# A change to a kernel

A Trainium2 kernel in raw Bass. Each change is traced through the code before it is run; then its result is given, and at the end why.

## The inputs

The reference program's inputs, by name, type and shape:

~~~text
x: float32 [16, 100, 512]
ctx_2048: float32 [16, 361, 512]
mask_BxS2_bk0: bool [16, 361]
g_xattn: float32 [1]
g_ffn: float32 [1]
L0_xattn_norm_w: float32 [512]
L0_xattn_wq: float32 [512, 512]
L0_xattn_wk: float32 [512, 512]
L0_xattn_wv: float32 [512, 512]
L0_xattn_wo: float32 [512, 512]
L0_xattn_wg: float32 [512, 512]
L0_ffn_gate_up_packed: int32 [2816, 64]
L0_ffn_gate_up_scales: float16 [4, 2816]
L0_ffn_down_packed: int32 [512, 176]
L0_ffn_down_scales: float16 [11, 512]
~~~

## The kernel

This version passes the check below. Parts that the changes do not touch are left out, as marked.

~~~python
from contextlib import ExitStack
import numpy as np
import concourse.bass as bass
from concourse import mybir
F32, F32R, BF16, F16 = mybir.dt.float32, mybir.dt.float32r, mybir.dt.bfloat16, mybir.dt.float16
I32, I16, U8 = mybir.dt.int32, mybir.dt.int16, mybir.dt.uint8
ALU = mybir.AluOpType
ACT = mybir.ActivationFunctionType
AXIS_X = mybir.AxisListType.X
B, L, D = 16, 100, 512
M = 361
HEADS, HD = 16, 32
KT = D // 128
NB = 4
GROUPS = B // NB
# ... lines 16 to 43 left out
def build(nc, x, ctx_tail, ctx_full, mask, mask_tail, g_xattn, g_ffn, norm_w, wq, wk, wv, wo, wg,
          packed, gu_scales, dn_scales, identity, shifts, x1_dram, gu_dram, dn_dram, out):
    es = ExitStack()
    with es:
# ... lines 48 to 150 left out
        bank = [es.enter_context(nc.psum_tensor(f"bank{i}", [128, 512], F32)) for i in range(8)]
# ... lines 152 to 175 left out
        s_pj, s_pjhi, s_pjlo = sem("projected"), sem("projection_hi"), sem("projection_lo")
# ... lines 177 to 181 left out
        s_gate, s_gated, s_x1 = sem("gate_ready"), sem("gated_ready"), sem("x1_ready")
        f_load, f_ctxhi, f_ctx, f_bias = sem("full_loaded"), sem("full_ctx_hi"), sem("full_ctx_split"), sem("full_bias")
        f_ln, f_pow, f_xn = sem("full_ln_chain"), sem("full_rstd"), sem("full_xn_ready")
        f_pj, f_pjhi, f_pjlo = sem("full_projected"), sem("full_projection_hi"), sem("full_projection_lo")
        f_sc, f_max, f_exp = sem("full_scores_ready"), sem("full_max_ready"), sem("full_exp_done")
        f_pt, f_pthi, f_ptlo = sem("full_probsT_ready"), sem("full_probsT_hi"), sem("full_probsT_lo")
        f_pv, f_inv, f_on = sem("full_attn_ready"), sem("full_inverse_ready"), sem("full_attn_normed")
        f_g, f_o, f_gate, f_gated, f_x1, f_st = (sem(f"full_{n}") for n in (
            "gate_projected", "out_projected", "gate_ready", "gated_ready", "x1_ready", "x1_stored"))
        s_apart = sem("waits_apart")
        s_pa = sem("full_path_done")
        s_stored = sem("x1_all_stored")
        s_words, s_dscale = [sem(f"words_loaded{s}") for s in range(2)], sem("down_scales_loaded")
        s_scale, s_scaleb, s_shifted = sem("scale_cut"), sem("scale_last_bit"), sem("codes_shifted")
        s_dec, s_left, s_kept = sem("piece_decoded"), sem("piece_left"), [sem(f"piece_kept{s}") for s in range(2)]
        s_unit = sem("gate_up_scales_cast")
        s_wgu, s_wdn = [sem(f"gate_up_weight{t}") for t in range(FT)], [sem(f"down_weight{c}") for c in range(FT)]
        s_xb = sem("x1_loaded")
        s_xr = [sem(f"x1_residual_loaded{s}") for s in range(2)]
        s_bln, s_bpow, s_mn = sem("ffn_ln_chain"), sem("ffn_rstd"), sem("mn_ready")
        s_mt, s_mthi, s_mtlo = sem("mT_ready"), sem("mT_hi"), sem("mT_lo")
        s_gu, s_ea, s_ed = sem("gate_up_ready"), sem("group_scaled_act"), sem("group_scaled_dve")
        s_gate_sum, s_up_sum = sem("gate_summed"), sem("up_summed")
        s_tg, s_sg, s_h, s_hhi, s_hlo = (sem(n) for n in ("tanh_gate", "silu_gate", "hidden_ready", "hidden_hi", "hidden_lo"))
        s_dn, s_sq, s_ms, s_rr, s_cy, s_yo = (sem(n) for n in ("down_chunk", "y_squared", "mean_square", "rrms_ready", "coef_ready", "out_ready"))
        s_out = [sem(f"out_stored{s}") for s in range(2)]
        block = es.enter_context(nc.Block())
        HI, LO = 0, 1
        def wait_apart(engine, semaphore, value):
            engine.wait_ge(semaphore, value)
            engine.sem_inc(s_apart, 1)
        STATS_AT, NORMED_AT, TURNED_AT = 6, {7: 0, 8: 1, 9: 2}, {8: 0, 9: 1, 10: 2}
        FIRST_AT = {11: 0, 12: 1, 13: 2, 14: 3, 15: 4}
        AT_LAST = ("H", 5, "T3", 6, "O0", "O1", 7, "O2", "O3", 8, 9, 10)
        STATS_BESIDE, NORM_BESIDE, TURN_BESIDE = (0, 1, 2), (3, 4, 5), (5, 7, 9)
        STATS_BESIDE_0, NORM_BESIDE_0, TURN_BESIDE_0 = (2, 3, 4), (5, 6, 7), (7, 8, 9)
        def beside_tile(j, t, of_first, of_others):
            tiles = of_others if j else of_first
            return [m for m, at in enumerate(tiles) if at == t and j + 1 < FGROUPS]
        def turned(j, m):
            return bank[(6, 7, 1)[m]] if j == 1 else bank[1]
        def banks_of(n):
            return (0, 2, 3) if n < 2 else (0, 2, 3, 4) if n < 8 else (0, 2, 3, 4, 5)
        PRODUCT_BANK, BEFORE, left_at = {}, {}, {}
        for n in range(FT * FGROUPS):
            for p in range(2 * KT):
                number = min(banks_of(n), key=lambda m: left_at.get(m, (-1, m)))
                PRODUCT_BANK[n, p], BEFORE[n, p] = number, left_at.get(number)
                left_at[number] = (n, p)
        def product_bank(j, t, i, k):
            return bank[PRODUCT_BANK[FT * j + t, KT * i + k]]
        def ring(first, count):
            return slice(first % RING, first % RING + count)
        def chunks_beside(j, t):
            chunks = [(n, c) for n in TILES_BESIDE[j] for c in range(FT)]
            per = len(TILES_BESIDE[j])
            return chunks[per * t:per * t + per]
        def tiles_done(j, t):
            if t == 0:
                j, t = j - 1, FT
            return [n for n, c in chunks_beside(j, t - 1) if c == FT - 1] if j > 0 else []
        def phase_barrier(engine):
            engine.sem_inc(s_pa, 1)
            engine.wait_ge(s_pa, 5)
        PASSES = ((HI, HI), (HI, LO), (LO, HI))
        def product(out_ap, lhs, rhs, tiles):
            last = None
            for t in range(tiles):
                for p, (a, b) in enumerate(PASSES):
                    last = nc.tensor.matmul(out_ap, lhs(a, t), rhs(b, t), start=t == 0 and p == 0,
                                            stop=t == tiles - 1 and p == 2)
            return last
        def product_lo_last(out_ap, lhs, rhs, tiles, wait_hi, wait_lo):
            wait_hi()
            for t in range(tiles):
                for p, a in enumerate((HI, LO)):
                    nc.tensor.matmul(out_ap, lhs(a, t), rhs(HI, t), start=t == 0 and p == 0, stop=False)
            last = None
            for t in range(tiles):
                wait_lo(t)
                last = nc.tensor.matmul(out_ap, lhs(HI, t), rhs(LO, t), start=False, stop=t == tiles - 1)
            return last
        HEAD = ["X0", "X1", "X2", "X3", "Q0", "K0"]
# ... lines 265 to 270 stand in the diff
            IN_STEPS += ([f"S{(i // HPG + 1) % HG}"] if i % HPG == SCORES_AT else []) + BESIDE[i % STEPS]
        USERS = IN_STEPS[IN_STEPS.index("X0"):] + IN_STEPS[:IN_STEPS.index("X0")]
        OF_LAST = [n for n in USERS if n[0] in "GTO" and n not in IN_STEPS[:IN_STEPS.index("X0")] and n != "T0"]
        OF_LAST += [n for n in ("S2", "S3") if n not in IN_STEPS[:IN_STEPS.index("X0")]]
        CYCLE = [n for n in USERS if n[0] != "S"]
        SPLIT_JOBS = [n for n in CYCLE if n[0] in "XQKABT"]
        NORM_AT = {6: (0, 1), 7: (2, 3)}
        CTX_AT = {9: (0, 1), 10: (2, 3)}
        MASK_AT = 11
        STAGES = [(q, stage) for q in range(len(KINDS)) for stage in range(5 if KINDS[q] == "d" else 4)]
        DECODE_AT = {((LOOP_FROM + n // 2) % STEPS, 1): STAGES[n:n + 2] for n in range(0, len(STAGES), 2)}
        CONTEXT_AT = 13
        FIRST_CYCLE = HEAD + [n for n in CYCLE if n not in OF_LAST and n not in HEAD]
        LAST_CYCLE = [n for n in CYCLE if n in OF_LAST]
        SPLIT_OF_LAST = sum(n[0] == "T" for n in OF_LAST)
        def order(c):
            return {0: FIRST_CYCLE, GROUPS: LAST_CYCLE}.get(c, CYCLE) if isinstance(c, int) else CYCLE
        BANK_OF = dict(G0=0, Q3=2, G1=1, K3=0, X0=3, T1=2, G2=1, X1=0, G3=1, X2=0, X3=2, K0=1, Q0=0, T2=2, A0=1, A1=0, A2=2,
# ... lines 289 to 295 stand in the diff
            if c == GROUPS:
                return [n for n in USERS if n in OF_LAST]
            return HEAD + ["S0"] + [n for n in USERS if n not in OF_LAST and n not in HEAD and n != "S0"]
        def bank_of(c, name):
            return ({0: BANK_OF_FIRST, GROUPS - 1: BANK_OF_THIRD, GROUPS: BANK_OF_LAST}.get(c, BANK_OF) if isinstance(c, int) else BANK_OF)[name]
        def job_bank(c, name):
            return bank[bank_of(c, name)]
        def split_count(c, name):
            if isinstance(c, int) and c in (0, GROUPS):
                before = len(SPLIT_JOBS) * c - SPLIT_OF_LAST if c else 0
                return before + [n for n in order(c) if n in SPLIT_JOBS].index(name) + 1
            return len(SPLIT_JOBS) * c - SPLIT_OF_LAST + SPLIT_JOBS.index(name) + 1
        def owner(c, name):
            return c - 1 if name in OF_LAST else c
        def exists(c, name):
            return not isinstance(c, int) or (1 <= c if name in OF_LAST else 0 <= c < GROUPS)
        def before_in_bank(c, name, number):
            while True:
                at = users(c).index(name) if name else len(users(c))
                for other in reversed(users(c)[:at]):
                    if number in range(2, 6) if other[0] == "S" else bank_of(c, other) == number:
                        return c, other
                c, name = c - 1, None
# ... lines 319 to 325 stand in the diff
            return [(g, i)] if not isinstance(g, int) or g < GROUPS else []
        def scores_at(g, i):
            if i % HPG != SCORES_AT:
                return []
            g, hg = (g, i // HPG + 1) if i // HPG + 1 < HG else (g + 1, 0)
            return [(g, hg)] if not isinstance(g, int) or g < GROUPS else []
        def last_step(g, i):
            return (g, i - 1) if i else (g - 1, STEPS - 1)
        def value_cols(name, vh, rows, blk):
            c, half = int(name[1]), "AB".index(name[0])
            cols = slice(HPG * 2 * VW * half, HPG * 2 * VW * (half + 1))
            return vb[vh][rows, c, blk, cols].rearrange("p (h w) -> p h w", w=VW)[:, :, 0:HD]
        def tails_do(engine):
            engine.wait_ge(s_setup, SETUP)
            return engine.value_load(tailsdo[0:1, 0:1], min_val=0, max_val=1)
        FULL_JOBS = [f"V{c}" for c in range(CHUNKS)] + ["X"] + [f"{k}{hg}" for hg in range(HG) for k in "KQT"]
        def full_count(b, name):
            return len(FULL_JOBS) * b + FULL_JOBS.index(name) + 1
        SETUP = 8
        PV_LOW = 256
        FJ, FO = bank[0], bank[1]
        @block.sync
        def _(sp):
            sp.dma_start(gates[:, 0:1], g_xattn.unsqueeze(0).broadcast_to([128, 1])).then_inc(s_gates, 16)
            sp.dma_start(gates[:, 1:2], g_ffn.unsqueeze(0).broadcast_to([128, 1])).then_inc(s_gates, 16)
            sp.dma_start(maskall[:, :], mask).then_inc(s_mask, 16)
            for b in range(NB):
                sp.dma_start(xn[:, b, :], x[b]).then_inc(s_x[b], 16)
            sp.dma_start(ident[:, :], identity).then_inc(s_ident, 16)
            sp.dma_start(normw[:, :], norm_w).then_inc(s_normw, 16)
            def load_weight(name, w):
                sp.dma_start(raw[name][:, :, :], w.rearrange("(k p) n -> p k n", p=128)).then_inc(s_w[name], 16)
            def load_tail_mask(g):
                sp.dma_start(mraw[:, :], mask_tail[bass.ds(g, 1), :].broadcast_to([128, KC])).then_inc(s_mraw, 16)
            def load_columns(name, w, cols, loaded):
                sp.dma_start(raw[name][:, :, cols], w.rearrange("(k p) n -> p k n", p=128)[:, :, cols]).then_inc(loaded, 16)
            load_columns("wq", wq, FIRST, s_w["wq"])
            sp.dma_start(ctx_raw[:, :, :], ctx_tail[0]).then_inc(s_ctx, 16)
            load_columns("wk", wk, FIRST, s_w["wk"])
            sp.dma_start(mraw[:, :], mask_tail[0:1, :].broadcast_to([128, KC])).then_inc(s_mraw, 16)
            load_weight("wv", wv)
            load_columns("wq", wq, OTHERS, s_others["wq"])
            load_columns("wk", wk, OTHERS, s_others["wk"])
            load_weight("wg", wg)
            load_weight("wo", wo)
            sp.dma_start(shift[:, :], shifts).then_inc(s_shift, 16)
            sp.dma_start(scale16[:, :], gu_scales).then_inc(s_scales, 16)
            def load_residual(g, b):
                sp.dma_start(xa[:, b % 2, :], x[bass.ds(NB * g + b, 1)].rearrange("o t d -> (o t) d")).then_inc(s_xa[b % 2], 16)
            def load_tokens(g, b):
                sp.wait_ge(s_pj, split_count(g, f"X{b}"))
                sp.dma_start(xn[:, b, :], x[bass.ds(NB * (g + 1) + b, 1)].rearrange("o t d -> (o t) d")).then_inc(s_x[b], 16)
            def load_context(g):
                wait_apart(sp, s_ctxlo, KT * (g + 1))
                sp.dma_start(ctx_raw[:, :, :], ctx_tail[bass.ds(g + 1, 1)].rearrange("o p k c -> (o p) k c")).then_inc(s_ctx, 16)
                wait_apart(sp, s_mb, g + 1)
                load_tail_mask(g + 1)
            def load_next(g):
                for b in range(NB):
                    load_tokens(g, b)
                load_context(g)
            def output(g, b, last=False):
                sp.wait_ge(s_x1, NB * g + b + 1)
                sp.dma_start(x1_dram[bass.ds(NB * g + b, 1)].rearrange("o t d -> (o t) d"), gate[b][:, :])\
                  .then_inc(s_x1st[b], 16)
                if b + 2 < NB:
                    load_residual(g, b + 2)
                elif not last:
                    load_residual(g + 1, b - 2)
            def load_piece(g, q):
                sp.dma_start(words[q % 2][:, :], packed[bass.ds(len(KINDS) * g + q, 1), :, :].broadcast_to([4, 32, D]))\
                  .then_inc(s_words[q % 2], 16)
            def load_scales(g, d):
                sp.dma_start(scale[:, :], dn_scales[bass.ds(KINDS.count("d") * g + d, 1), :].broadcast_to([128, 2 * D]))\
                  .then_inc(s_dscale, 16)
            def keep(g, q, r):
                sp.wait_ge(s_left, LEFT[-1] * g + LEFT[q] + r + 1)
                if KINDS[q] == "u":
                    to = gu_dram[bass.ds(KINDS.count("u") * g + KINDS[:q].count("u"), 1), :, :]
                else:
# ... lines 406 to 447 left out
            def cycle(g, last=False):
                for i in range(LOOP_FROM, LOOP_FROM + STEPS):
# ... lines 450 to 453 left out
                    for name in BESIDE[i]:
# ... lines 455 to 460 left out
                    elif i == CONTEXT_AT:
                        sp.wait_ge(s_pj, split_count(GROUPS - 1, "X3"))
# ... lines 463 to 486 left out
            with sp.If(tails_do(sp)):
# ... lines 488 to 497 left out
                sp.wait_ge(s_pj, split_count(GROUPS - 1, "B2"))
                load_gate_up(range(0, 4))
                sp.wait_ge(s_pj, split_count(GROUPS - 1, "Q3"))
                load_gate_up(range(4, 5))
                sp.wait_ge(s_pj, split_count(GROUPS - 1, "K3"))
# ... lines 503 to 522 left out
            with sp.Else():
                sp.wait_ge(s_pjlo, len(HEAD))
# ... lines 525 to 546 left out
        def _(pool):
            nc.gpsimd.memset(halfpow[:, :], -0.5).then_inc(s_pconst, 1)
            nc.gpsimd.memset(ones[:, :], 1.0).then_inc(s_pconst, 1)
            def mask_bias(g):
                wait_apart(pool, s_mraw, 16 * (g + 1))
                if not isinstance(g, int) or g:
# ... lines 553 to 569 left out
            def step(g, i, last=False):
                if not isinstance(g, int) or g or i:
# ... lines 572 to 651 left out
            with pool.If(tails_do(pool)):
                for i in range(LOOP_FROM):
# ... lines 654 to 656 left out
                with pool.Fori(0, GROUPS - 1) as g:
                    for i in range(LOOP_FROM, STEPS):
                        step(g, i)
                    for i in range(LOOP_FROM):
                        step(g + 1, i)
                for i in range(LOOP_FROM, STEPS):
                    step(GROUPS - 1, i, True)
                for part_of in AT_LAST:
                    if part_of == "H":
                        attn_norm(GROUPS - 1, STEPS - 1)
                    elif isinstance(part_of, int):
# ... lines 668 to 682 left out
        def _(act):
# ... lines 684 to 691 left out
            def ctx_hi(g, k):
                if k == 0:
                    act.wait_ge(s_ctx, 16 * (g + 1))
                    if not isinstance(g, int) or g:
                        act.wait_ge(s_pj, split_count(g - 1, "K3"))
                nc.scalar.activation(ctxT[HI][:, k, :], ctx_raw[:, k, :], ACT.Copy).then_inc(s_ctxhi, 1)
            def job_hi(c, name):
                n = int(name[1])
                src = job_bank(c, name)
                if name[0] == "G":
                    act.wait_ge(s_g, NB * owner(c, name) + n + 1)
                    if not isinstance(owner(c, name), int) or owner(c, name):
                        act.wait_ge(s_x1st[n], 16 * owner(c, name) + 16)
                    nc.scalar.activation(gate[n][:, :], src[0:L, :], ACT.Tanh, scale=0.5).then_inc(s_gate, 1)
                    return
                act.wait_ge(s_pj, split_count(c, name))
# ... lines 708 to 722 left out
            def exp_step(g, i):
                n = STEPS * g + i
                act.wait_ge(s_max, n + 1)
                if not isinstance(n, int) or n >= 2:
# ... lines 727 to 731 left out
            def probsT_hi(g, i):
                n = STEPS * g + i
                act.wait_ge(s_pt, n + 1)
                if not isinstance(n, int) or n >= 2:
# ... lines 736 to 738 left out
            def attn_low(g, i):
                n = STEPS * g + i
                act.wait_ge(s_pv, n + 1)
                if not isinstance(n, int) or n:
                    act.wait_ge(s_pvsum, n)
                nc.scalar.activation(pv_low[:, :], PV[0:L, PV_LOW:PV_LOW + NB * VW], ACT.Copy).then_inc(s_pvlow, 1)
            def step(g, i, last=False):
                probsT_hi(g, i)
                if not isinstance(g, int) or g or i:
# ... lines 748 to 860 left out
            with act.If(tails_do(act)):
# ... lines 862 to 867 left out
                for i in range(LOOP_FROM):
# ... lines 869 to 871 left out
                with act.Fori(0, GROUPS - 1) as g:
                    for i in range(LOOP_FROM, STEPS):
                        step(g, i)
                    for i in range(LOOP_FROM):
                        step(g + 1, i)
                for i in range(LOOP_FROM, STEPS):
                    step(GROUPS - 1, i, True)
                for part_of in AT_LAST:
                    if part_of == "H":
                        attn_low(GROUPS - 1, STEPS - 1)
                    elif part_of == "T3":
                        job_hi(GROUPS, "T3")
                    elif isinstance(part_of, int):
                        ffn_tile(0, part_of)
                rest()
            with act.Else():
# ... lines 888 to 891 left out
                act.wait_ge(s_pjlo, len(HEAD))
# ... lines 893 to 921 left out
        def _(dve):
# ... lines 923 to 932 left out
            def job_lo(c, name):
                n = int(name[1])
                dve.wait_ge(s_pjhi, split_count(c, name))
# ... lines 936 to 951 left out
                last.then_inc(s_pjlo, 1)
# ... lines 953 to 974 left out
            def attn_sum(g, i):
                n = STEPS * g + i
                dve.wait_ge(s_pvlow, n + 1)
                if not isinstance(n, int) or n >= 2:
# ... lines 979 to 982 left out
            def output(g, b):
                n = NB * g + b
                dve.wait_ge(s_gate, n + 1)
# ... lines 986 to 992 left out
            def step(g, i, last=False, cycle=None):
# ... lines 994 to 1002 left out
                if not isinstance(g, int) or g or i:
# ... lines 1004 to 1123 left out
            def mT_lo(j, m):
                rows = ROWS[m]
                dve.wait_ge(s_mthi, 3 * j + m + 1)
                nc.vector.tensor_tensor(mT[j % 2][LO][:, :, 128 * m:128 * m + rows],
                                        turned(j, m)[:, 0:KT * rows].rearrange("p (k t) -> p k t", k=KT),
                                        mT[j % 2][HI][:, :, 128 * m:128 * m + rows].bitcast(F32), ALU.subtract).then_inc(s_mtlo, 1)
# ... lines 1130 to 1211 left out
            with dve.If(tails_do(dve)):
# ... lines 1213 to 1217 left out
                for i in range(LOOP_FROM):
# ... lines 1219 to 1222 left out
                with dve.Fori(0, GROUPS - 1) as g:
                    for i in range(LOOP_FROM, STEPS):
                        step(g, i, cycle=g)
                    for i in range(LOOP_FROM):
                        step(g + 1, i, cycle=g)
                for i in range(LOOP_FROM, STEPS):
                    step(GROUPS - 1, i, True)
                for part_of in AT_LAST:
                    if part_of == "H":
                        attn_sum(GROUPS - 1, STEPS - 1)
                    elif part_of == "T3":
                        job_lo(GROUPS, "T3")
                    elif isinstance(part_of, int):
# ... lines 1236 to 1239 left out
            with dve.Else():
# ... lines 1241 to 1243 left out
                dve.wait_ge(s_pjlo, len(HEAD))
# ... lines 1245 to 1312 left out
        def _(pe):
            def open_bank(c, name, number):
# ... lines 1315 to 1321 left out
                elif other[0] == "G":
                    pe.wait_ge(s_gate, NB * owner(c, other) + n + 1)
                elif other[0] == "O":
                    pe.wait_ge(s_gated, NB * c + n + 1)
                else:
                    pe.wait_ge(s_pjlo, split_count(c, other))
            def job(c, name):
# ... lines 1329 to 1331 left out
                if name[0] in "AB":
                    cols = slice(HALF * "AB".index(name[0]), HALF * "AB".index(name[0]) + HALF)
# ... lines 1334 to 1344 left out
                    for k in range(KT):
                        last = nc.tensor.transpose(dst[:, L * k:L * k + L], xn[:, n, 128 * k:128 * k + 128], ident[0:L, 0:L])
                elif name[0] == "Q":
                    weights, tokens = (lambda a, k: W["wq"][a][:, k, 128 * n:128 * n + 128]), (lambda a, k: xT[a][:, k, :])
                    if n == 0:
                        last = product_lo_last(dst[:, 0:GT], weights, tokens, KT, lambda: pe.wait_ge(s_pjhi, split_count(c, "X3")),
                                               lambda k: pe.wait_ge(s_pjlo, split_count(c, "X3")) if k == 0 else None)
                    else:
                        last = product(dst[:, 0:GT], weights, tokens, KT)
                elif name[0] == "T":
                    pe.wait_ge(s_on, STEPS * owner(c, name) + HPG * n + HPG)
                    for b in range(NB):
                        last = nc.tensor.transpose(dst[:, L * b:L * b + L], o[n % 2][:, b, :], ident[0:L, 0:L])
                elif name[0] == "G":
                    last = product(dst[0:L, :], lambda a, k: xT[a][:, k, L * n:L * n + L], lambda a, k: W["wg"][a][:, k, :], KT)
                    last.then_inc(s_g, 1)
                    return
                else:
                    pe.wait_ge(s_pjhi, split_count(c, "T3"))
                    for k in range(KT):
                        for half in (HI, LO):
                            nc.tensor.matmul(dst[0:L, :], oT[HI][:, k, L * n:L * n + L], W["wo"][half][:, k, :],
                                             start=k == 0 and half == HI, stop=False)
                    pe.wait_ge(s_pjlo, split_count(c, "T3"))
                    for k in range(KT):
                        last = nc.tensor.matmul(dst[0:L, :], oT[LO][:, k, L * n:L * n + L], W["wo"][HI][:, k, :],
                                                start=False, stop=k == KT - 1)
                    last.then_inc(s_o, 1)
                    return
                last.then_inc(s_pj, 1)
            def scores(g, hg):
                n = STEPS * g + HPG * hg
                behind = max(f"K{hg}", f"Q{hg}", key=order(g).index)
                if hg == 0:
                    pe.wait_ge(s_mb, g + 1)
                for h in range(HPG):
                    open_bank(g + 1 if f"S{hg}" in OF_LAST else g, f"S{hg}", 2 + h)
                    nc.tensor.matmul(SC[h][0:L, 0:KC], ones[HD * h:HD * h + 1, :], mb[HD * h:HD * h + 1, :], start=True, stop=False)
                pe.wait_ge(s_pjhi, split_count(g, behind))
                for p, (qh, kh) in enumerate(PASSES):
                    if p == 1:
                        pe.wait_ge(s_pjlo, split_count(g, behind))
                    for b in range(NB):
                        keys = slice(TAIL * b, TAIL * b + TAIL)
                        for h in range(HPG):
                            rows = slice(HD * h, HD * h + HD)
                            done = b == NB - 1 and p == 2
                            last = nc.tensor.matmul(SC[h][0:L, keys], qT[qh][rows, L * b:L * b + L], kT[kh][rows, keys],
                                                    start=False, stop=done)
                            if done:
                                last.then_inc(s_sc, 1)
            def transpose_probs(g, i):
                n = STEPS * g + i
                pe.wait_ge(s_exp, n + 1)
                if not isinstance(n, int) or n:
                    pe.wait_ge(s_ptlo, n)
                for c in range(CHUNKS):
                    last = nc.tensor.transpose(PT[:, L * c:L * c + L], probs[i % 2][:, CHUNK * c:CHUNK * c + CHUNK], ident[0:L, 0:L])
                last.then_inc(s_pt, 1)
            def attend(g, i):
                n = STEPS * g + i
                pe.wait_ge(s_ptlo, n + 1)
                if i in (0, STEPS // 2):
                    pe.wait_ge(s_pjlo, split_count(g, "B2" if i else "A2"))
                if not isinstance(n, int) or n:
                    pe.wait_ge(s_pvsum, n)
                both = PV[0:L, :].rearrange("t (a w) -> t a w", a=2)
                for c in (0, 2, 1):
                    cols = slice(VW * c, VW * c + 2 * VW)
                    nc.tensor.matmul(both[:, :, cols].rearrange("t a (b w) -> t a b w", w=VW), pT[i % 2][HI][:, c, :],
                                     vb_both[:, :, c, :, VW * i:VW * i + VW], start=c == 0, stop=False)
                    last = nc.tensor.matmul(both[:, 0, cols].rearrange("t (b w) -> t b w", w=VW), pT[i % 2][LO][:, c, :],
                                            vb[HI][:, c, :, VW * i:VW * i + VW], start=False, stop=c == 1)
                last.then_inc(s_pv, 1)
            def step(g, i, last=False):
                transpose_probs(g, i)
                if not isinstance(g, int) or g or i:
                    attend(*last_step(g, i))
                for ahead in scores_at(g, i):
                    scores(*ahead)
                if isinstance(g, int) and (g, i) == (0, 5):
                    pe.wait_ge(s_split["wg"], KT)
                for c, name in beside(g, i):
                    job(c, name)
                if isinstance(g, int) and (g, i) == (0, 0):
                    pe.wait_ge(s_split["wk"], 1 + KT)
                if last and i in TURNED_AT:
                    if i == min(TURNED_AT):
                        pe.wait_ge(s_gate, NB * (GROUPS - 1) + 2)
                    transpose_tile(0, TURNED_AT[i])
                if last and i in FIRST_AT:
                    ffn_tile(0, FIRST_AT[i], True)
            pe.wait_ge(s_pconst, 2)
            pe.wait_ge(s_setup, 5)
            nc.tensor.matmul(FLAGS[0:L, 0:2 * B], ones[0:B, :], flagdiag[:, :, :].rearrange("p f b -> p (f b)"), start=True, stop=True)\
              .then_inc(s_flags, 1)
            pe.wait_ge(s_ident, 16)
            for b in range(NB):
                job(0, f"X{b}")
            pe.wait_ge(s_split["wq"], KT)
            job(0, "Q0")
            pe.wait_ge(s_split["wk"], 1)
            job(0, "K0")
            def transpose_tile(j, m):
                rows = ROWS[m]
                wait_apart(pe, s_mn, 3 * j + m + 1)
                if j == 2 and m == 0:
                    pe.wait_ge(s_mtlo, 6)
                elif j != 1 and (j or m):
                    pe.wait_ge(s_mtlo, 3 * j + m)
                for k in range(KT):
                    last = nc.tensor.transpose(turned(j, m)[:, rows * k:rows * k + rows],
                                               mn[m][0:rows, 128 * k:128 * k + 128], ident[0:rows, 0:rows])
                last.then_inc(s_mt, 1)
            def open_bank_of(n, p, beside_attention):
                if BEFORE[n, p] is not None:
                    n, p = BEFORE[n, p]
                    if p % KT < 2:
                        pe.wait_ge(s_ea, 4 * n + 2 * (p // KT) + p % KT + 1)
                    else:
                        pe.wait_ge(s_ed, 4 * n + 2 * (p // KT) + p % KT - 1)
# ... lines 1466 to 1472 stand in the diff
                n = int(name[1:] or 0)
                if name == FULL_JOBS[0]:
                    pe.wait_ge(f_ctx, b + 3 + CHUNKS)
                else:
                    pe.wait_ge(f_pjlo, full_count(b, name) - 1)
                if name[0] == "V":
                    last = product(FJ[:, :], lambda a, k: ctxT[a][:, k, CHUNK * n:CHUNK * n + CHUNK],
                                   lambda a, k: W["wv"][a][:, k, :], KT)
                elif name[0] == "X":
                    pe.wait_ge(f_xn, b + 1)
                    for k in range(KT):
                        last = nc.tensor.transpose(FJ[:, L * k:L * k + L], xn[:, 0, 128 * k:128 * k + 128], ident[0:L, 0:L])
                elif name[0] == "Q":
                    last = product(FJ[:, 0:L], lambda a, k: W["wq"][a][:, k, 128 * n:128 * n + 128],
                                   lambda a, k: xT[a][:, k, 0:L], KT)
                elif name[0] == "K":
                    last = product(FJ[:, 0:KC], lambda a, k: W["wk"][a][:, k, 128 * n:128 * n + 128],
                                   lambda a, k: ctxT[a][:, k, :], KT)
                else:
                    pe.wait_ge(f_on, HEADS * b + HPG * n + HPG)
                    last = nc.tensor.transpose(FJ[:, 0:L], o[0][:, 0, :], ident[0:L, 0:L])
                last.then_inc(f_pj, 1)
            def products(j, t, i, beside_attention):
                if t == 0 and i == 0:
                    pe.wait_ge(s_mtlo, 3 * j + 3)
                if j == 0 and i == 0:
                    pe.wait_ge(s_wgu[t], 16)
                for k in range(KT):
                    open_bank_of(FT * j + t, KT * i + k, beside_attention)
                    for half in (HI, LO):
                        last = nc.tensor.matmul(product_bank(j, t, i, k)[:, 0:TG], wgu[t][:, k, 128 * i:128 * i + 128], mT[j % 2][half][:, k, :],
                                                start=half == HI, stop=half == LO)
                    last.then_inc(s_gu, 1)
            def down(n, c):
                rows, slot = OTILES[n], n % 2
                cols = ring(128 * n, rows)
                if c == 0 and n >= 2:
                    pe.wait_ge(s_yo, n - 1)
                if n == 0:
                    pe.wait_ge(s_wdn[c], 32)
                pe.wait_ge(s_hlo, FT * ((128 * n + rows - 1) // TG) + c + 1)
                for p, (a, b) in enumerate(PASSES):
                    last = nc.tensor.matmul(bank[6 + slot][0:rows, :], hT[c][a][:, cols], wdn[c][b][:, :],
                                            start=c == 0 and p == 0, stop=c == FT - 1 and p == 2)
                last.then_inc(s_dn, 1)
            def ffn_tile(j, t, beside_attention=False):
                for m in beside_tile(j, t, TURN_BESIDE_0, TURN_BESIDE):
                    if (j, m) == (0, 2):
                        pe.wait_ge(s_gated, NB * (GROUPS + 1))
                    transpose_tile(j + 1, m)
                chunks = chunks_beside(j, t)
                products(j, t, 0, beside_attention)
                for n, c in chunks[:1]:
                    down(n, c)
                products(j, t, 1, beside_attention)
                for n, c in chunks[1:]:
                    down(n, c)
            def rest():
                for j in range(1, FGROUPS):
                    for t in range(FT):
                        ffn_tile(j, t)
                for n in TILES_BESIDE[FGROUPS]:
                    for c in range(FT):
                        down(n, c)
            with pe.If(tails_do(pe)):
                scores(0, 0)
                pe.wait_ge(s_split["wv"], KT)
                job(0, "A0")
                job(0, "A1")
                pe.wait_ge(s_vones, VALUES_SET)
                job(0, "A2")
                pe.wait_ge(s_split["wq"], 2 * KT)
                for i in range(LOOP_FROM):
                    step(0, i)
                pe.wait_ge(s_split["wo"], KT)
                with pe.Fori(0, GROUPS - 1) as g:
                    for i in range(LOOP_FROM, STEPS):
                        step(g, i)
                    for i in range(LOOP_FROM):
                        step(g + 1, i)
                for i in range(LOOP_FROM, STEPS):
                    step(GROUPS - 1, i, True)
                for part_of in AT_LAST:
                    if part_of == "H":
                        attend(GROUPS - 1, STEPS - 1)
                    elif isinstance(part_of, int):
# ... lines 1559 to 1562 left out
            with pe.Else():
                for name, parts in (("wq", 2 * KT), ("wk", 1 + KT), ("wv", KT), ("wg", KT), ("wo", KT)):
                    pe.wait_ge(s_split[name], parts)
                pe.wait_ge(s_pjlo, len(HEAD))
# ... lines 1567 to 1620 left out
        both = [hidden_order(w[:, i * FF:(i + 1) * FF], 1).reshape(w.shape[0], FT, 1, 128) for i in range(2)]
# ... lines 1622 to 1656 left out
~~~

## The check

Each version is built for the chip and then run in the instruction-level simulator with its race detector on. The run must end, and the outputs must be finite and agree with the reference within bounds. A version can fail by a data race, a semaphore race, a deadlock, NaN or inf, wrong values, a read of memory that it has not written, or a refusal by the build. The simulator fills memory that was never written with NaN and refuses most reads of bytes that still belong to an earlier tile.

## Change 1, to the kernel above

~~~diff
--- before.py
+++ after.py
@@ -265,6 +265,7 @@
         BESIDE = {0: ["Q1", "B0"], 1: ["K1", "T3", "B1"], 2: ["O0"], 3: ["O1", "B2"], 4: ["Q2", "O2"], 5: ["O3", "K2", "T0"],
                   6: ["G0"], 7: ["Q3", "G1"], 8: ["K3", "X0"], 9: ["T1", "G2", "X1"], 10: ["G3", "X2"], 11: ["X3", "K0"],
                   12: ["Q0"], 13: ["T2", "A0"], 14: ["A1"], 15: ["A2"]}
+        BESIDE_OF_LAST = {**BESIDE, 9: ["T1"], 10: [], 11: ["G2"], 12: ["G3"]}
         LOOP_FROM, AHEAD, SCORES_AT = 6, 2, 2
         IN_STEPS = []
         for i in range(LOOP_FROM, LOOP_FROM + STEPS):
@@ -289,7 +290,7 @@
                        Q1=1, B0=3, K1=0, T3=2, B1=3, O0=1, O1=0, B2=2, Q2=1, O2=0, O3=1, K2=0, T0=1)
         BANK_OF_FIRST = {**BANK_OF, **dict(X0=3, X1=0, X2=4, X3=2, A0=0, A1=1, A2=0)}
         BANK_OF_THIRD = {**BANK_OF, **dict(G0=0, G1=1, Q3=2, K3=0)}
-        BANK_OF_LAST = {**BANK_OF, **dict(T1=2, G2=0, G3=0, T2=1, T3=1, O0=1, O1=5, O2=1, O3=5)}
+        BANK_OF_LAST = {**BANK_OF, **dict(T1=2, G2=1, G3=1, T2=1, T3=1, O0=1, O1=5, O2=1, O3=5)}
         def users(c):
             if not isinstance(c, int) or 0 < c < GROUPS:
                 return USERS
@@ -319,7 +320,8 @@
                 if isinstance(c, int) and c < 0:
                     return None
         def beside(g, i):
-            jobs = [(g + (i >= LOOP_FROM and IN_STEPS.index(n) >= IN_STEPS.index("X0")), n) for n in BESIDE[i]]
+            names = BESIDE_OF_LAST[i] if isinstance(g, int) and g == GROUPS - 1 else BESIDE[i]
+            jobs = [(g + (i >= LOOP_FROM and IN_STEPS.index(n) >= IN_STEPS.index("X0")), n) for n in names]
             return [job for job in jobs if exists(*job)]
         def step_ahead(g, i):
             g, i = (g, i + AHEAD) if i + AHEAD < STEPS else (g + 1, i + AHEAD - STEPS)
@@ -1466,7 +1468,7 @@
                 elif PRODUCT_BANK[n, p] == 5:
                     pe.wait_ge(s_gated, NB * (GROUPS + 1))
                 elif beside_attention and PRODUCT_BANK[n, p] == 0:
-                    pe.wait_ge(s_gate, NB * GROUPS)
+                    pe.wait_ge(s_pjlo, split_count(GROUPS - 1, "K3"))
                 elif beside_attention:
                     pe.wait_ge(s_exp, STEPS * GROUPS - HPG + PRODUCT_BANK[n, p] - 1)
             def full_job(b, name):
~~~

### Trace

1. The diff, in order.
- Hunk 1 adds `BESIDE_OF_LAST`: G2 moves from step 9 to 11, G3 from step 10 to 12.
- Hunk 2 moves G2 and G3 of `BANK_OF_LAST` from bank 0 to bank 1.
- Hunk 3 makes `beside` use the new table when g is the int GROUPS-1 = 3.
- Hunk 4 replaces the bank-0 wait of the first FFN tile, `s_gate` >= 16, with `s_pjlo` at the count of K3 of group 3.

2. Which jobs exist in the last group? USERS starts X0 T1 G2 X1 S3 G3 X2 and ends S2 G0 Q3 G1 K3. OF_LAST is T1 G2 G3 T2 T3 O0 to O3 and S3. With c = 4, `exists` keeps only OF_LAST names. The old extra jobs were step 9: T1, G2; step 10: G3; step 13: T2. The new ones are step 9: T1; step 11: G2; step 12: G3; step 13: T2. X1, X2, X3, K0 and Q0 have c = 4 and drop out either way, so no needed job is lost. Inside the Fori, g is not an int; in the peeled steps before it g is 0, so the new table serves only the last group.

3. Do counts shift? `split_count` covers names in XQKABT, and T1, T2, T3 keep their order. `s_g` still counts G0, G1, G2, G3 in order, so `s_gate` keeps its meaning. `users(4)` still lists G2 ahead of S3, though S3 now issues at step 10 before G2. S3 uses banks 2 to 5 and G2 uses bank 1, so that stale order touches no shared bank. This closes.

4. Hunk 4: who used bank 0 last? `users(3)` reversed begins with K3, which `BANK_OF_THIRD` puts in bank 0. Cycle 4 now has T1 in 2, T2 and T3 in 1, the O jobs in 1 and 5, and G2, G3 in 1. `job_lo` increments `s_pjlo` for K3 after its split reads, and earlier bank-0 users were chained through `open_bank`. The replaced wait is sufficient, and K3 at step 8 comes before the tile at step 11, so it is reachable.

5. Bank 1 has another user outside USERS: `turned(0, m)` returns `bank[1]`. `TURNED_AT` is {8: 0, 9: 1, 10: 2}. At step 8, PE waits `s_gate` >= 4*3 + 2 = 14, so G1 has been read. `transpose_tile(0, 1)` then waits `s_mtlo` >= 1 and `transpose_tile(0, 2)` waits `s_mtlo` >= 2. Tile 2 is written at the end of step 10; DVE's `mT_lo` reads `turned(0, 2)` and raises `s_mtlo` to 3.

6. What orders G2 after that read? At step 11 PE runs `transpose_probs(3, 11)`, `attend(3, 10)`, then `job(4, G2)`, and only afterwards `ffn_tile(0, 0, True)`. `before_in_bank(4, G2, 1)` skips T1 (bank 2), goes to cycle 3, skips K3 (bank 0) and finds G1. The printed branch then waits `s_gate` >= 4*3 + 1 + 1 = 14, already met at step 8. It knows nothing of the turned tiles.

7. Can a wait elsewhere in step 11 cover it? `transpose_probs(3, 11)`, with n = 59, waits `s_exp` >= 60 and `s_ptlo` >= 59. `attend(3, 10)` waits `s_ptlo` >= 59 and `s_pvsum` >= 58. These concern softmax pieces of step 10 and earlier; none names `s_mthi` or `s_mtlo`. The DVE and ACT step bodies and the start of `open_bank` are left out, so an indirect order through them cannot be excluded, but no printed line gives one. The wait that covers tile 2 is `pe.wait_ge(s_mtlo, 3 * j + 3)` in `products` at t = 0, i = 0, which follows G2.

8. Why was the earlier use sound? T2, also in bank 1, issues at step 13, after that `s_mtlo` >= 3 wait at step 11. G2 and G3 then sat in bank 0. The new G2 is the first bank-1 job placed between tile 2's write and that wait.

9. Consequence: G2's matmuls write `dst[0:L, :]` of bank 1 with start set while DVE may still be reading the turned tile 2. The Trainium skill's PSUM page says a TensorE write and a VectorE read on one bank and quadrant at once raise a collision rather than stall. The partitions overlap from 0 upward.

10. The rest of the chain: G3 finds G2 and waits `s_gate` >= 15; T2 finds G3 and waits 16. ACT supplies these from `s_g`, provided its hidden step follows `beside`; no cycle shows in the printed lines.

11. Forecast: the bank-0 replacement and counts hold, while G2 over the third turned tile in bank 1 has no ordering on the printed lines. The race detector should report that first; damaged mT values would be a later effect.

Verdict before the run: it fails with a data race (chance of passing: 13 in 100).

### Result

The version failed with a data race.

~~~text
PsumBankConflict: PSUM bank conflict (core 0): Activation READ(bank1) and the earlier PE WRITE(bank1) both use PSUM bank 1, partitions 0-31, and nothing orders them: the earlier instruction is PE instruction #2494 and engine Activation is only synchronized with PE instructions through #2474.
Prior Instruction I-10058 :  PE Matmult out=[dt.float32@bank1_set:[[512, 100], [1, 512]]] in=[dt.float32r@wg_lo_set+1536:[[2048, 128], [1, 512]], dt.float32r@xT_hi_set+1400:[[1600, 128], [1, 100]]] start_tensor_calc=False stop_tensor_calc=False tile_size=(128, 128) tile_position=(0, 0) 
Current Instruction I-2529 : ACT Activation wait:S[mT_ready]>=3 out=[dt.float32r@mT0_hi_set+256:[[1280, 128], [320, 4], [1, 64]]] in=[dt.float32@bank1_set:[[512, 128], [1, 256]], 0, 1, 0] func=ActivationFunctionType.Copy  update:S[mT_hi]++1
~~~

## Trying a fix

Steps 6 and 9 found this: PE #2494 is G2's write to bank 1, and Activation I-2529 reads turned tile 2 there after `mT_ready` >= 3. G2 needs `s_mtlo` >= 3 beforehand; waiting in `job` keeps the new steps and bank.

~~~diff
--- before.py
+++ after.py
@@ -1359,4 +1359,6 @@
                         last = nc.tensor.transpose(dst[:, L * b:L * b + L], o[n % 2][:, b, :], ident[0:L, 0:L])
                 elif name[0] == "G":
+                    if isinstance(c, int) and c == GROUPS and n == 2:
+                        pe.wait_ge(s_mtlo, 3)
                     last = product(dst[0:L, :], lambda a, k: xT[a][:, k, L * n:L * n + L], lambda a, k: W["wg"][a][:, k, :], KT)
                     last.then_inc(s_g, 1)
~~~

`mT_lo` of tile 2 follows its `s_mthi`, so count 3 covers both readers. Activation had seen PE only through #2474, before G2, so its copy needs nothing from G2; DVE's place in left-out lines is likely similar. G3 and T2 follow through `s_gate`. The remaining risk is a hidden fault: G2 and G3 now read `xT` and `wg` later, and left-out loads or buffers may reuse that space. Chance of passing: 66 in 100.

The patched version passed the check.

The run confirms that G2 behind `s_mtlo` >= 3 passes and ends without deadlock, so the earlier DVE `mT_lo`, a guess at left-out lines, waits for nothing that G2 gives; the patched version was not run on a chip. The patch cures the fault. It gives up only G2's overlap with the tile's last readers; `products` asks for the same count later in step 11. The new steps, bank 1 and the bank-0 wait all stay.

## Why change 1 failed

The deciding rule is the Trainium skill's PSUM page's, enforced by the check: accesses by two engines to one bank and quadrant need an order. Before the change G2 and G3 sat in bank 0, and T2, the next job in bank 1, came only after the wait in `products`. A chip could be harmed, depending on timing: that page says a collision raises an error and spoils data, and G2 may overwrite the tile before ACT copies it (not run).

The trace in hindsight. The forecast was right. Step 6 decided it: G2's bank check yields only `s_gate` >= 14 and "knows nothing of the turned tiles". Steps 5, 8 and 9 supply the bank-1 overlap. One false statement stands in step 7: the waits "concern softmax pieces of step 10 and earlier"; `s_exp` >= 60 with n = 59 is step 11's own exp. The conclusion there still holds. Step 9 pictures DVE reading, while the message names ACT's copy; both are readers of that tile. Step 7 left an indirect order through left-out ACT and DVE lines open; the message settles that for ACT. Step 10's chain leans on left-out lines; the patched version shows no deadlock.

To carry over. When a job moves to another step or another PSUM bank, check it against every user of that bank, including tiles the bank bookkeeping does not list, and find the wait that follows their last reader.
